# A change to a kernel

A Trainium2 kernel in raw Bass. Each change is traced through the code before it is run; then its result is given, and at the end why.

## The inputs

From the reference program:

~~~python
kernel_name = 'mk_conv_attn_hybrid_d2_conv_nchw512_r4_289ad9'
~~~

The reference program's inputs, by name, type and shape:

~~~text
x: float32 [16, 128, 16, 16]
L0_conv_Wq: float32 [16, 128]
L0_conv_bq: float32 [16]
L0_conv_Wk: float32 [16, 128]
L0_conv_bk: float32 [16]
L0_conv_Wv: float32 [128, 128]
L0_conv_bv: float32 [128]
L0_conv_gamma: float32 [1]
L1_attn_Wq: float32 [128, 128]
L1_attn_Wk: float32 [128, 128]
L1_attn_Wv: float32 [128, 128]
L1_attn_Wo: float32 [128, 128]
L1_ffn_router_w: float32 [128, 8]
L1_ffn_router_b: float32 [8]
L1_ffn_w1: float32 [8, 128, 256]
L1_ffn_b1: float32 [8, 256]
L1_ffn_wg: float32 [8, 256, 256]
L1_ffn_bg: float32 [8, 256]
L1_ffn_wv: float32 [8, 256, 256]
L1_ffn_bv: float32 [8, 256]
L1_ffn_w2: float32 [8, 256, 128]
L1_ffn_b2: float32 [8, 128]
~~~

## The kernel

This version passes the check below. Parts that the changes do not touch are left out, as marked.

~~~python
from contextlib import ExitStack
import concourse.bass as bass
import numpy as np
from concourse import mybir
F32 = mybir.dt.float32
F32R = mybir.dt.float32r
BF16 = mybir.dt.bfloat16
U32 = mybir.dt.uint32
I32 = mybir.dt.int32
ALU = mybir.AluOpType
ACT = mybir.ActivationFunctionType
AX = mybir.AxisListType
B = 16
C = 128
N = 256
P = 128
TPB = N // P
NT = B * TPB
TOK = B * N
KD = 16
H = 8
HD = 16
E = 8
TOP = 2
FF = 256
GN_EPS = 1e-5
LN_EPS = 1e-5
SCALE = 0.25
RING = 3
ROW_RING = 4
STACK = 6 * HD
QROWS = STACK + 3
LOADS = 6
PART = 32
ROW = C + 2
PAIR = 2 * P
SLOTS = TOK + PAIR
MAXT = TOK // PAIR
ST = 39
assert ST >= (TOP * TOK + E * (PAIR - 1)) // PAIR
LANES = 12
WORDS = -(-ST // 8)
ROUTE = 22
GN = ((0, 1), (1, 4), (4, 8), (8, B))
RAMP = 4
LAST_GROUP = RAMP + 1
EXPERT_AT = {2: 4, 3: 5, 4: 7, 5: 9, 6: 12, 7: 16}
SPARE = ST - TOP * TOK // PAIR
PADS = E + SPARE
FIRST_COLS = (("gavg", P), ("ident", P), ("wkv", C + KD), ("wq", KD), ("bkv", C + KD), ("bq", 1), ("gamma", 1))
LATER_COLS = (("lower", P), ("awq", C), ("awk", C), ("awv", C), ("awo", 2 * C), ("rw", E), ("rb", E),
              ("target", 2 * NT), ("prefer", E), ("first_slot", E), ("step", MAXT), ("upto", E * E),
              ("tile_no", ST), ("powers", 8))
N_FIRST = sum(n for _, n in FIRST_COLS)
N_COLS = N_FIRST + sum(n for _, n in LATER_COLS)
def need(eng, sem, items, per=1, cap=None):
    v = items * per
    if isinstance(v, int):
        if cap is not None:
            v = min(v, cap * per)
        if v <= 0:
            return
    eng.wait_ge(sem, v)
def done(eng, sem, images, per=1, extra=0):
    v = images * per + extra
    if isinstance(v, int):
        v = min(v, B * per)
        if v <= 0:
            return
    eng.wait_ge(sem, v)
def waits_after(eng, met, waits, most=None):
# ... lines 72 to 81 left out
    for w, v in zip(waits, values):
        if not isinstance(v, int) or v > 0:
            eng.wait_ge(w[0], v)
def done_after(eng, met, *waits):
    waits_after(eng, met, waits, B)
def need_after(eng, met, *waits):
    waits_after(eng, met, waits)
def part(t, a):
    return t[:, a:6 - a:5 - 2 * a, :]
def halves(t):
    return t[:].rearrange("p (a n) -> p a n", a=2)
def live(b):
    return not isinstance(b, int) or 0 <= b < B
def within(j):
    return not isinstance(j, int) or 0 <= j < ST
def pick(t, i, n=1):
    return t[:, bass.ds(i, n), :].rearrange("p a n -> p (a n)")
def front(b):
    return RAMP <= b < B
def steps(eng, step, last, first=RAMP - 1):
    for t in range(first, last):
        step(t, t % 2)
def expert_words(eng, packed):
    return [eng.value_load(packed[0:1, g:g + 1], min_val=0, max_val=E ** 8 - 1) for g in range(WORDS)]
def expert_of(eng, words, j):
    return eng.snap((words[j // 8] // E ** (j % 8)) % E)
# ... lines 108 to 123 left out
def hybrid_block(nc, x, cols, w1_t, b1, wg, bg, wv, bv2, w2, b2, pad, out):
    ctx = ExitStack()
    with ctx:
        def sb(name, shape, dt=F32):
            return ctx.enter_context(nc.sbuf_tensor(name, shape, dt))
        def ps(name, shape, dt=F32):
            return ctx.enter_context(nc.psum_tensor(name, shape, dt))
        def sem(name):
            return ctx.enter_context(nc.semaphore(name))
        X = sb("X", [P, B, N])
        T = sb("T", [P, NT, C])
        A = sb("A", [P, E, 2 * FF])
# ... lines 136 to 138 left out
        cs = sb("cs", [P, N_COLS])
        idb = sb("idb", [P, P], BF16)
        tri = sb("tri", [P, P], BF16)
        ones = sb("ones", [P, P], BF16)
# ... lines 143 to 159 left out
        ag1 = [sb(f"ag1{p}", [P, TPB, 2]) for p in range(2)]
        nm1 = [sb(f"nm1{p}", [P, TPB]) for p in range(2)]
        ve1 = [sb(f"ve1{p}", [P, TPB]) for p in range(2)]
        rs1 = [sb(f"rs1{p}", [P, TPB]) for p in range(2)]
        nb1 = [sb(f"nb1{p}", [P, TPB]) for p in range(2)]
        tn1 = [sb(f"tn1{p}", [P, TPB, C]) for p in range(2)]
        xnT = [sb(f"xnT{p}", [P, N]) for p in range(2)]
# ... lines 167 to 170 left out
        mrest = [sb(f"mrest{p}", [P, H * TPB]) for p in range(2)]
        mparts = [sb(f"mparts{p}", [P, 3, H * TPB], BF16) for p in range(2)]
        mrow = [sb(f"mrow{p}", [3 * H * TPB, P], BF16) for p in range(2)]
        oT = [sb(f"oT{p}", [P, 16, 32]) for p in range(2)]
        rden = [sb(f"rden{p}", [P, 16]) for p in range(2)]
# ... lines 176 to 224 left out
        MX = [ps(f"MX{i}", [P, 2, N]) for i in range(2)]
        EX = [ps(f"EX{i}", [P, 2, N]) for i in range(2)]
        PV = ps("PV", [P, 2, N])
        W = [ps(f"W{i}", [P, 512]) for i in range(3)]
        scr = nc.dram_tensor("qk_parts", (B, 6, P, N), BF16, kind="Internal").ap()
        slots = nc.dram_tensor("slots", (E * SLOTS + SPARE * PAIR, ROW), F32, kind="Internal").ap()
        res = nc.dram_tensor("res", (TOP * TOK + PADS * PAIR, C), F32, kind="Internal").ap()
# ... lines 232 to 248 left out
        def pair_of_rows(t, flat):
            return t[:].rearrange(flat)[:, 0:2 * ROW].rearrange("p (k c) -> p k c", c=ROW)
# ... lines 251 to 280 left out
        fin = [t[:].rearrange("p r n -> p (r n)").bitcast(F32)[:, 0:B // 2 * N].rearrange("p (b n) -> p b n", n=N)
               for t in (qst, kst)]
        names = """awo_ld one_ld x_ld0 x_ld1 x_ld2 x_ld3 warm_ok f_ld c_ld z_pool z_dve g_bn g_ag g_sq g_m2 g_mm g_all g_sqm g_var
            g_eps g_rstd g_shift idb_ok xn_ok xs_ok kv_mm kv_ok q_mm q_ok vk_mm vk_ok out_mm x1_ok
            t1_mm T_ok bn1 agg1 nm1_ok ve1_ok rs1_ok nb1_ok tn1_ok t2_mm xnT_ok qk_mm hi_ok rest_ok
            mid_ok lo_ok v_mm v_ok vaug_ok parts_st stack_ld mx_mm mx_ok mp0 mr0 mp1 mp2 mT_mm mT_ok
            mrow_ld ex_mm ex_ok pv_mm oT_ok rden_ok onrm_ok ao_ok wo_mm t2_ok bn2 agg2 nm2_ok ve2_ok
            rs2_ok nb2_ok tn2_ok t3_mm x2T_ok rt_mm lg_ok z_cum ones_ok w_ld fold_ld0 fold_ld1 fold_ld2 fold_ld3 fold_ld4 fold_ld5 fold_ld6 fold_ld7 bgv_ld bgvT_mm bgvT_ok
            fold_mm A_ok fbias_mm brow_ok browT_mm bias_ok route lexp_ok rank_mm copy_ok tag_ok gate_ok
            row_st0 row_st1 row_st2 row_st3 cend_ok cnt_mm cnt_ok tab tab_ok pad_st pad2_st slot_ld0 slot_ld1
            slot_ld2 slot_ld3 slot_ld4 slot_ld5 slot_ld6 slot_ld7 slot_ld8 slot_ld9 slot_ld10 slot_ld11 xT_mm xT_ok Ae_ok gate_mm val_mm sg_ok gT_ok
# ... lines 292 to 294 left out
        def pad_slots(eng, experts, pad_ok):
            eng.wait_ge(s["cnt_ok"], 1)
            for e in experts:
                n_e = eng.value_load(cnt_i[0:1, e:e + 1], min_val=0, max_val=TOK)
                eng.dma_start(slots[bass.ds(n_e + e * SLOTS, PAIR), :], pad[e]).then_inc(s[pad_ok], 16)
        def rows_sent(eng, b):
            if b >= 0:
                eng.wait_ge(s[f"row_st{b % ROW_RING}"], 16 * TOP * TPB * (b // ROW_RING + 1))
        block = ctx.enter_context(nc.Block())
        @block.sync
        def _(sp):
            def load_images(g):
                lo, hi = GN[g]
                sp.dma_start(X[:, lo:hi, :], x[lo:hi].rearrange("b c n -> c b n")).then_inc(s[f"x_ld{g}"], 16)
            def load_expert(e):
                if e >= 4:
                    sp.wait_ge(s["xn_ok"], 4 * (e - 3))
                    sp.wait_ge(s["xs_ok"], 4 * (e - 3))
                sp.dma_start(fold_1[e], w1_t[e].rearrange("(k f) d -> f k d", f=P)).then_inc(s[f"fold_ld{e}"], 16)
                for n, w in enumerate((wg, wv)):
                    sp.dma_start(fold_w[e][:, :, n * FF:(n + 1) * FF], w[e].rearrange("(k f) n -> f k n", f=P)
                                 ).then_inc(s[f"fold_ld{e}"], 16)
# ... lines 317 to 328 left out
            def step(t, p):
                b, q = t - 4, p
                if live(b):
                    ring = b % RING if isinstance(b, int) else sp.snap(b % RING)
                    done(sp, s["mT_ok"], b + 1)
                    for part in range(3):
                        d = qst[STACK + part:STACK + part + 1, bass.ds(ring, 1), :]
                        sp.dma_start(d.rearrange("p o (r t) -> p (o r) t", t=P),
                                     mrow[q][part * H * TPB:(part + 1) * H * TPB, :]
                                     ).then_inc(s["mrow_ld"], 16)
                b = t - 2
                if live(b):
                    ring = b % RING if isinstance(b, int) else sp.snap(b % RING)
                    done_after(sp, (s["x_ld0"], 16), (s["parts_st"], b + 1, 16),
                               (s["ex_mm"], b - RING + 1, H))
                    src = scr[bass.ds(b, 1)].rearrange("o a (d h) t -> (o a d) h t", h=H)
# ... lines 345 to 406 left out
                             fin[2 * g // (B // 2)][:, b:b + 2, :]).then_inc(s["out_st"], 16)
            sp.wait_ge(s["out_st"], 16 * B // 2)
        @block.gpsimd
        def _(pool):
            pool.memset(neg_half[:], -0.5).then_inc(s["z_pool"], 1)
            for p in range(2):
                pool.memset(vaug[p][:], 0.0).then_inc(s["z_pool"], 1)
            pool.wait_ge(s["z_pool"], 3)
            for p in range(2):
                pool.memset(vaug[p][:, :, :, HD:HD + 1], 1.0).then_inc(s["z_pool"], 1)
            def group_roots(lo, hi, again):
                pool.wait_ge(s["g_eps"], again + 1)
                pool.tensor_tensor(grstd[:, lo:hi], gvar[:, lo:hi], neg_half[:, lo:hi],
                                   ALU.pow).then_inc(s["g_rstd"], 1)
            group_roots(*GN[0], 0)
            pool.wait_ge(s["z_pool"], 5)
            pool.wait_ge(s["g_rstd"], 1)
            pool.memset(ones[:], 1.0).then_inc(s["ones_ok"], 1)
            met = (s["z_pool"], 5)
            def scatter_rows(b, q, n):
                done_after(pool, met, (s["route"], b + 1, ROUTE), (s["copy_ok"], b + 1),
                           (s["tag_ok"], b + 1), (s["gate_ok"], b + 1))
                for k in range(TPB):
                    pool.indirect_dma_start(
                        out=slots, out_offset=bass.IndirectOffsetOnAxis(ap=dest[q][:, n, k:k + 1], axis=0),
                        in_=rows[b % ROW_RING][:, n, k, :], in_offset=None
                        ).then_inc(s[f"row_st{b % ROW_RING}"], 16)
            def lo_parts(b, q):
                done(pool, s["mid_ok"], b + 1)
                done(pool, s["parts_st"], b - 1, 16)
                pool.tensor_tensor(part(parts[q], 2), halves(rest[q]), part(parts[q], 1),
                                   ALU.subtract).then_inc(s["lo_ok"], 1)
            def root_of_t(b):
                root(b, b % 2, nm1, ve1, rs1, nb1, "nm1_ok", "ve1_ok", "rs1_ok", "nb1_ok", "tn1_ok")
            def step(t, p):
                o = 1 - p
                b, q = t - 5, o
                if live(b):
                    done(pool, s["rden_ok"], b + 1)
                    done(pool, s["ao_ok"], b - 1)
                    pool.tensor_tensor(onrm[q][:].rearrange("p b (g d) -> p g b d", g=2),
                                       oT[q][:, :, 0:HD].rearrange("p (g b) d -> p g b d", g=2),
                                       rden[q][:].rearrange("p (g b o) -> p g b o", g=2, o=1).broadcast_to([P, 2, 8, HD]),
                                       ALU.mult).then_inc(s["onrm_ok"], 1)
                if live(t - 7):
                    scatter_rows(t - 7, o, 0)
                if live(t - 1):
                    lo_parts(t - 1, o)
                if live(t - 7):
                    scatter_rows(t - 7, o, 1)
                b, q = t - 3, o
                if live(b):
                    m = mneg[q][:].rearrange("p h k -> p (h k)")
                    done_after(pool, met, (s["mx_ok"], b + 1, H), (s["mT_mm"], b - 1))
                    pool.tensor_scalar(mparts[q][:, 0, :], m, 1.0, 0.0, ALU.mult, ALU.add).then_inc(s["mp0"], 1)
                    done(pool, s["mp0"], b + 1)
                    pool.tensor_tensor(mrest[q][:], m, mparts[q][:, 0, :], ALU.subtract).then_inc(s["mr0"], 1)
                    done_after(pool, met, (s["mr0"], b + 1))
                    pool.tensor_scalar(mparts[q][:, 1, :], mrest[q][:], 1.0, 0.0, ALU.mult,
                                       ALU.add).then_inc(s["mp1"], 1)
                    done(pool, s["mp1"], b + 1)
                    pool.tensor_tensor(mparts[q][:, 2, :], mrest[q][:], mparts[q][:, 1, :],
                                       ALU.subtract).then_inc(s["mp2"], 1)
                if t == LAST_GROUP:
                    group_roots(*GN[3], 3)
                b, q = t, p
                if front(b):
                    root(b, q, nm1, ve1, rs1, nb1, "nm1_ok", "ve1_ok", "rs1_ok", "nb1_ok", "tn1_ok")
                b, q = t - 5, o
                if live(b):
                    root(b, q, nm2, ve2, rs2, nb2, "nm2_ok", "ve2_ok", "rs2_ok", "nb2_ok", "tn2_ok")
            def root(b, q, nm, ve, rs, nb, nm_ok, ve_ok, rs_ok, nb_ok, used):
                done(pool, s[used], b - 1, TPB)
                done(pool, s[ve_ok], b + 1)
                pool.tensor_tensor(rs[q][:], ve[q][:], neg_half[:, 0:TPB], ALU.pow).then_inc(s[rs_ok], 1)
                done(pool, s[nm_ok], b + 1)
                done(pool, s[rs_ok], b + 1)
                pool.tensor_tensor(nb[q][:], nm[q][:], rs[q][:], ALU.mult).then_inc(s[nb_ok], 1)
            group_roots(*GN[1], 1)
            root_of_t(0)
            lo_parts(0, 0)
            root_of_t(1)
            group_roots(*GN[2], 2)
            root_of_t(2)
            lo_parts(1, 1)
            root_of_t(3)
            steps(pool, step, B + 7)
            for j in range(ST):
                for k in range(2):
                    pool.wait_ge(s["ys_ok"], 2 * j + k + 1)
                    pool.indirect_dma_start(
                        out=res, out_offset=bass.IndirectOffsetOnAxis(ap=target[j % LANES][:, k, :], axis=0),
                        in_=ys[j % 4][:, k, :], in_offset=None).then_inc(s[f"res_st{j % 4}"], 16)
        @block.scalar
        def _(act):
            act.dma_start(cs[:, 0:N_FIRST], cols[:, 0:N_FIRST]).then_inc(s["f_ld"], 16)
            act.wait_ge(s["z_pool"], 1)
            act.activation(warm[:], neg_half[:, 0:1], ACT.Exp).then_inc(s["warm_ok"], 1)
            def head_exp(b, h):
                done(act, s["ex_mm"], b, H, h + 1)
                done(act, s["pv_mm"], b - 1, 2, h // 4 + 1)
                act.activation(prob[:, h, :, :], EX[h % 2][:], ACT.Exp, scale=SCALE).then_inc(s["ex_ok"], 1)
            def norm_x(b, p):
                for g in range(len(GN)):
                    if b == GN[g][0]:
                        act.wait_ge(s["g_shift"], 2 * (g + 1))
                done(act, s["q_mm"], b - 1)
                act.activation(xn[p][:], pick(X, b), ACT.Identity, scale=grstd[:, bass.ds(b, 1)],
                               bias=gshift[:, bass.ds(b, 1)]).then_inc(s["xn_ok"], 1)
            def norm_plus_x(b, p):
                done(act, s["x1_ok"], b - 1)
                act.activation(xs[p][:], pick(X, b), ACT.Identity, scale=grstd1[:, bass.ds(b, 1)],
                               bias=gshift[:, bass.ds(b, 1)]).then_inc(s["xs_ok"], 1)
            def layer_norm(b, q, rs, nb, tn, nb_ok, tn_ok, used):
                done_after(act, (s["c_ld"], 16), (s[nb_ok], b + 1), (s[used], b - 1))
                for k in range(TPB):
                    act.activation(tn[:, k, :], pick(T, TPB * b + k), ACT.Identity, scale=rs[q][:, k:k + 1],
                                   bias=nb[q][:, k:k + 1]).then_inc(s[tn_ok], 1)
            def first_norm(b, q):
                layer_norm(b, q, rs1, nb1, tn1[q], "nb1_ok", "tn1_ok", "t2_mm")
            def normed_columns(b, q):
                done(act, s["t2_mm"], b + 1)
                done(act, s["v_mm"], b - 1)
                act.copy(xnT[q][:], W[0][:, 0:N]).then_inc(s["xnT_ok"], 1)
            def vk_columns(b, q):
                done(act, s["vk_mm"], b + 1)
                done(act, s["out_mm"], b - 1)
                act.activation(vkz[q][0:KD, :], W[1][0:KD, 0:C], ACT.Copy,
                               scale=gamma_c).then_inc(s["vk_ok"], 1)
            def query(b, q, bank):
                done(act, s["q_mm"], b + 1)
                act.activation(qz[q][0:KD, :], bank, ACT.Identity, bias=bq_c).then_inc(s["q_ok"], 1)
            def rows_of_t(b):
                done(act, s["t1_mm"], b + 1)
                act.copy(pick(T, TPB * b, TPB), W[2][:, 0:N]).then_inc(s["T_ok"], 1)
            def hi_parts(b, q):
                done(act, s["qk_mm"], b + 1)
                done(act, s["parts_st"], b - 1, 16)
                act.copy(part(parts[q], 0), halves(W[0])).then_inc(s["hi_ok"], 1)
            def mid_parts(b, q):
                done(act, s["rest_ok"], b + 1)
                act.copy(part(parts[q], 1), halves(rest[q])).then_inc(s["mid_ok"], 1)
            def values(b, bank):
                done(act, s["v_mm"], b + 1)
                done(act, s["vaug_ok"], b - RING + 1)
                act.copy(pick(vring, b % RING), bank).then_inc(s["v_ok"], 1)
            def folded(*experts):
                for e in experts:
                    act.wait_ge(s["fold_mm"], e + 1)
                    act.copy(pick(A, e), (EX[1] if e < 2 else MX[e % 2])[:].rearrange("p a n -> p (a n)")).then_inc(s["A_ok"], 1)
            def step(t, p):
                o = 1 - p
                e = live(t - 4)
                if live(t - 1):
                    first_norm(t - 1, o)
                if t == RAMP - 1:
                    folded(0)
                b, q = t - 6, p
                if live(b):
                    rows_sent(act, b - ROW_RING)
                    layer_norm(b, q, rs2, nb2, rows2[b % ROW_RING], "nb2_ok", "tn2_ok", "t3_mm")
                if live(t - 1):
                    normed_columns(t - 1, o)
                if front(t):
                    vk_columns(t, p)
                b, q = t - 6, p
                if live(b):
                    done(act, s["t3_mm"], b + 1)
                    done(act, s["rt_mm"], b - 1)
                    act.copy(x2T[q][:], W[2][:, 0:N]).then_inc(s["x2T_ok"], 1)
                if live(t - 1):
                    hi_parts(t - 1, o)
                if front(t):
                    query(t, p, W[2][0:KD, 0:N])
                if t < RAMP:
                    norm_x(t + 1, o)
                    norm_plus_x(t + 1, o)
                b, q = t - 6, p
                if live(b):
                    done(act, s["tn2_ok"], b + 1, TPB)
                    r = rows[b % ROW_RING]
                    act.copy(r[:, 1, :, 0:C], r[:, 0, :, 0:C]).then_inc(s["copy_ok"], 1)
                    act.copy(r[:, :, :, C + 1].bitcast(U32), tgt[:, :, bass.ds(TPB * b, TPB)]).then_inc(s["tag_ok"], 1)
                if live(t - 1):
                    mid_parts(t - 1, o)
                b, q = t - 4, p
                if live(b):
                    done(act, s["v_ok"], b + 1)
                    done(act, s["pv_mm"], b - 1, 2)
                    act.copy(vaug[q][:, :, :, 0:HD].rearrange("p k h d -> p (k h) d"),
                             pick(vring, b % RING).rearrange("p (r d) -> p r d", d=HD)
                             ).then_inc(s["vaug_ok"], 1)
                if live(t - 1):
                    values(t - 1, W[2][:, 0:N])
                if t == B + 3:
                    for h in range(3):
                        head_exp(t - 4, h)
                b, q = t - 6, p
                if live(b):
                    done(act, s["route"], b, ROUTE, 1)
                    for k in range(TPB):
                        act.activation(lexp[q][:, k, :], lg[q][:, k, :], ACT.Exp,
                                       bias=lneg[q][:, k, :]).then_inc(s["lexp_ok"], 1)
                if e and t != B + 3:
                    for h in range(3):
                        head_exp(t - 4, h)
                if front(t):
                    rows_of_t(t)
                if e:
                    head_exp(t - 4, 3)
                    head_exp(t - 4, 4)
                if e:
                    head_exp(t - 4, 5)
                if t >= RAMP and live(t + 1):
                    norm_x(t + 1, o)
                if e:
                    head_exp(t - 4, 6)
                if e:
                    head_exp(t - 4, 7)
                if t >= RAMP and live(t + 1):
                    norm_plus_x(t + 1, o)
                if t == RAMP - 1:
                    folded(1)
                b, q = t - 3, o
                if live(b):
                    done(act, s["mT_mm"], b + 1)
                    done(act, s["mrow_ld"], b - 1, 48)
                    act.copy(mrow[q][:], W[2][0:3 * H * TPB, 0:P // 2].bitcast(BF16)).then_inc(s["mT_ok"], 1)
                if t == B + 4:
                    folded(2)
                if t == B + 5:
                    folded(3, 4)
            act.wait_ge(s["f_ld"], 16)
            act.dma_start(cs[:, N_FIRST:], cols[:, N_FIRST:]).then_inc(s["c_ld"], 16)
            norm_x(0, 0)
            norm_plus_x(0, 0)
            spare_q, spare_v = EX[0][0:KD, 0, :], PV[:, 0, :]
            query(0, 0, spare_q)
            vk_columns(0, 0)
            rows_of_t(0)
            norm_x(1, 1)
            first_norm(0, 0)
            normed_columns(0, 0)
            query(1, 1, spare_q)
            vk_columns(1, 1)
            norm_plus_x(1, 1)
            hi_parts(0, 0)
            norm_x(2, 0)
            rows_of_t(1)
            mid_parts(0, 0)
            values(0, spare_v)
            norm_plus_x(2, 0)
            query(2, 0, spare_q)
            vk_columns(2, 0)
            norm_x(3, 1)
            rows_of_t(2)
            norm_plus_x(3, 1)
            first_norm(1, 1)
            query(3, 1, spare_q)
            normed_columns(1, 1)
            vk_columns(3, 1)
            hi_parts(1, 1)
            rows_of_t(3)
            mid_parts(1, 1)
            values(1, spare_v)
            steps(act, step, B + 6)
            pad_slots(act, range(E // 2, E), "pad2_st")
            folded(5, 6, 7)
            act.wait_ge(s["tab_ok"], 2)
            words = expert_words(act, packed)
            act.wait_ge(s["lo_ok"], B)
            act.wait_ge(s["fold_mm"], E)
            act.wait_ge(s["fbias_mm"], E)
            act.wait_ge(s["bias_ok"], 2)
            for j in range(-2, ST + 1):
                i, q = j + 2, j % 2
                if within(i):
                    need(act, s["xT_mm"], i + 1)
                    need(act, s["val_mm"], i - 1)
                    act.copy(xT[q][:], MX[q][:, 0, :]).then_inc(s["xT_ok"], 1)
                i, q = j, j % 2
                if within(i):
# ... lines 689 to 703 left out
            for n, bank in enumerate(banks):
                act.wait_ge(s["fin_mm"], n + 1)
                act.copy(pick(fin[n // 4], 2 * (n % 4), 2), bank).then_inc(s["fin_ok"], 1)
        @block.vector
        def _(dve):
# ... lines 709 to 712 left out
            def channel_stats(lo, hi):
                for b in range(lo, hi):
                    for g in range(len(GN)):
                        if b == GN[g][0]:
                            dve.wait_ge(s[f"x_ld{g}"], 16)
                    dve.bn_stats(gstat[:, b, :], X[:, b, :]).then_inc(s["g_bn"], 1)
            def channel_moments(lo, hi, again):
                dve.wait_ge(s["g_bn"], hi)
                for b in range(lo, hi):
                    dve.bn_aggr(gagg[:, b, :], gstat[:, b, :]).then_inc(s["g_ag"], 1)
                dve.wait_ge(s["g_ag"], hi)
                v = slice(lo, hi)
                dve.tensor_tensor(gtmp[:, v], gagg[:, v, 0], gagg[:, v, 0], ALU.mult).then_inc(s["g_sq"], 1)
                dve.wait_ge(s["g_sq"], again + 1)
                dve.tensor_tensor(gagg[:, v, 1], gagg[:, v, 1], gtmp[:, v], ALU.add).then_inc(s["g_m2"], 1)
            def group_variance(lo, hi, again, means=None):
                v = slice(lo, hi)
                if means is None:
                    means = MX[0][:, 0, 2 * lo:2 * hi]
                dve.wait_ge(s["g_mm"], again + 1)
                dve.tensor_copy(gall[:, v, :].rearrange("p b k -> p (b k)"), means).then_inc(s["g_all"], 1)
                dve.wait_ge(s["g_all"], again + 1)
                dve.tensor_tensor(gtmp[:, v], gall[:, v, 0], gall[:, v, 0], ALU.mult).then_inc(s["g_sqm"], 1)
                dve.wait_ge(s["g_sqm"], again + 1)
                dve.tensor_tensor(gvar[:, v], gall[:, v, 1], gtmp[:, v], ALU.subtract).then_inc(s["g_var"], 1)
                dve.wait_ge(s["g_var"], again + 1)
                dve.tensor_scalar(gvar[:, v], gvar[:, v], GN_EPS, None, ALU.add).then_inc(s["g_eps"], 1)
            def group_scales(lo, hi, again):
                v = slice(lo, hi)
                dve.wait_ge(s["g_rstd"], again + 1)
                dve.scalar_tensor_tensor(gshift[:, v], gall[:, v, 0], -1.0, grstd[:, v], ALU.mult,
                                         ALU.mult).then_inc(s["g_shift"], 1)
                dve.tensor_scalar(grstd1[:, v], grstd[:, v], 1.0, None, ALU.add).then_inc(s["g_shift"], 1)
# ... lines 746 to 749 left out
            dve.wait_ge(s["f_ld"], 16)
            dve.tensor_copy(idb[:], ident).then_inc(s["idb_ok"], 1)
            dve.wait_ge(s["z_cum"], 2)
            def over(v, n):
                return v.broadcast_to([P, v.shape[1], n])
            def along(v, k):
                return v.rearrange("p (o n) -> p o n", o=1).broadcast_to([P, k, v.shape[1]])
            def router(b, q):
                n = [0]
                def did(ins):
                    n[0] += 1
                    ins.then_inc(s["route"], 1)
                def wait():
                    done(dve, s["route"], b, ROUTE, n[0])
                did(dve.tensor_reduce(lneg[q][:], lg[q][:], AX.X, ALU.max, negate=True))
                yield
# ... lines 766 to 802 left out
                dve.tensor_copy(rows[b % ROW_RING][:, :, :, C], gates[q][:].rearrange("p c k o -> p c (k o)")
                                ).then_inc(s["gate_ok"], 1)
                assert n[0] == ROUTE - 4
                yield
            def send_to_slots(b, q):
                done(dve, s["rank_mm"], b + 1)
                dve.tensor_tensor(slot[q][:], W[2][:, 0:TPB * E].rearrange("p (k e) -> p k e", k=TPB),
                                  along(first_slot, TPB), ALU.add).then_inc(s["route"], 1)
                done(dve, s["route"], b, ROUTE, ROUTE - 3)
                for c in range(2):
                    dve.tensor_tensor(pickd[q][:, c], onehot[q][:, c], slot[q][:], ALU.mult).then_inc(s["route"], 1)
                rows_sent(dve, b - 2)
                done(dve, s["route"], b, ROUTE, ROUTE - 1)
                with nc.allow_low_precision(reason="slots are whole numbers, summed in float32"):
                    dve.tensor_reduce(dest[q][:].rearrange("p c k -> p (c k)"),
                                      pickd[q][:].rearrange("p c k e -> p (c k) e"), AX.X,
                                      ALU.add).then_inc(s["route"], 1)
            met = (s["x_ld0"], 16)
            def row_max(b, p, c):
                k, pair = c // 4, c % 4
                done(dve, s["mx_mm"], b, H, c + 1)
                if c == 0:
                    done(dve, s["mp2"], b - 1)
                dve.tensor_reduce(mneg[p][:, 2 * pair:2 * pair + 2, k], MX[c % 2][:], AX.X, ALU.max,
                                  negate=True).then_inc(s["mx_ok"], 1)
            def stats(b, q, st, ag, ve, nm, ready, bn, agg, ve_ok, nm_ok, used, route):
                done_after(dve, met, (s[ready], b + 1))
                for k in range(TPB):
                    dve.bn_stats(st[q][:, k, :], pick(T, TPB * b + k)).then_inc(s[bn], 1)
                next(route, None)
                for k in range(TPB):
                    done_after(dve, met, (s[used], b - 1), (s[bn], b, TPB, k + 1))
                    dve.bn_aggr(ag[q][:, k, :], st[q][:, k, :]).then_inc(s[agg], 1)
                next(route, None)
                done(dve, s[agg], b + 1, TPB)
                dve.tensor_scalar(ve[q][:], ag[q][:, :, 1], LN_EPS, None, ALU.add).then_inc(s[ve_ok], 1)
                dve.tensor_scalar(nm[q][:], ag[q][:, :, 0], -1.0, None, ALU.mult).then_inc(s[nm_ok], 1)
            def key_values(b, q):
                done(dve, s["kv_mm"], b + 1)
                done(dve, s["vk_mm"], b - 1)
                dve.tensor_tensor(kvT[q][:], W[1][:, 0:TPB * (C + KD)].rearrange("p (k n) -> p k n", k=TPB),
                                  bkv_b.rearrange("p (o n) -> p o n", o=1).broadcast_to([P, TPB, C + KD]),
                                  ALU.add).then_inc(s["kv_ok"], 1)
            def first_sum(b, q):
                done(dve, s["out_mm"], b + 1)
                done(dve, s["xs_ok"], b + 1)
                done(dve, s["t1_mm"], b - 1)
                dve.tensor_tensor(x1[q][:], W[1][:, 0:N], xs[q][:], ALU.add).then_inc(s["x1_ok"], 1)
            def first_stats(b, q, route):
                stats(b, q, st1, ag1, ve1, nm1, "T_ok", "bn1", "agg1", "ve1_ok", "nm1_ok", "nb1_ok", route)
            def remainder(b, q):
                done(dve, s["hi_ok"], b + 1)
                done(dve, s["lo_ok"], b - 1)
                dve.tensor_tensor(halves(rest[q]), halves(W[0]), part(parts[q], 0),
                                  ALU.subtract).then_inc(s["rest_ok"], 1)
            def bias_rows(i):
                dve.wait_ge(s["lo_ok"], B)
                dve.wait_ge(s["fbias_mm"], 4 * i + 4)
                dve.tensor_copy(brow[i], EX[i][:].rearrange("p a n -> p (a n)")).then_inc(s["brow_ok"], 1)
            def bias_columns(i):
                dve.wait_ge(s["browT_mm"], i + 1)
                v = EX[i][:].rearrange("p a n -> p (a n)").rearrange("p (e m r) -> p e m r", e=E // 2, r=32)
                dve.tensor_tensor(bias[:, 4 * i:4 * i + 4, :].rearrange("p e (n k) -> p e n k", n=2),
                                  v[:, :, :, 0].rearrange("p e (n k) -> p e n k", n=2),
                                  bgv[:, 4 * i:4 * i + 4], ALU.add).then_inc(s["bias_ok"], 1)
            def step(t, p):
                o = 1 - p
                m = live(t - 3)
                def row_maxima(*cs):
                    if m:
                        for c in cs:
                            row_max(t - 3, o, c)
                row_maxima(0)
                if front(t):
                    key_values(t, p)
                if live(t - 7):
# ... lines 879 to 882 left out
                if live(b):
                    done(dve, s["pv_mm"], b + 1, 2)
                    done(dve, s["onrm_ok"], b - 1)
                    dve.transpose(oT[q][:].rearrange("p a r -> p (a r)"),
                                  PV[:].rearrange("p a n -> p (a n)")).then_inc(s["oT_ok"], 1)
                    done(dve, s["oT_ok"], b + 1)
                    dve.reciprocal(rden[q][:], oT[q][:, :, HD]).then_inc(s["rden_ok"], 1)
                if t == B + 3:
                    dve.wait_ge(s["bgvT_mm"], 1)
                    dve.tensor_copy(bgvT[:], MX[1][:, 0, 0:4 * E]).then_inc(s["bgvT_ok"], 1)
                    dve.wait_ge(s["bgvT_ok"], 1)
                row_maxima(1, 2)
                b, q = t - 5, o
                if live(b):
                    done(dve, s["onrm_ok"], b + 1)
                    done(dve, s["wo_mm"], b - 1)
                    dve.transpose(ao[q][:],
                                  onrm[q][:].rearrange("p a r -> p (a r)")).then_inc(s["ao_ok"], 1)
                if live(t - 1):
                    remainder(t - 1, o)
                if t == LAST_GROUP:
                    group_variance(*GN[3], 3, W[1][:, 0:2 * (B - GN[3][0])])
                b, q = t - 6, p
                if live(b):
                    done(dve, s["rt_mm"], b + 1)
                    dve.tensor_tensor(lg[q][:], W[1][:, 0:TPB * E].rearrange("p (k e) -> p k e", k=TPB),
                                      along(rb_b, TPB), ALU.add).then_inc(s["lg_ok"], 1)
                    done(dve, s["lg_ok"], b + 1)
                    route = router(b, q)
                else:
                    route = iter(())
                def maximum(c):
                    next(route, None)
                    row_maxima(c)
                    next(route, None)
                next(route, None)
                row_maxima(3, 4)
                if front(t):
                    first_sum(t, p)
                if t == LAST_GROUP + 1:
                    group_scales(*GN[3], 3)
                maximum(5)
                next(route, None)
                b, q = t - 5, o
                if live(b):
                    done(dve, s["wo_mm"], b + 1)
                    dve.tensor_tensor(pick(T, TPB * b, TPB), pick(T, TPB * b, TPB), W[0][:, 0:N],
                                      ALU.add).then_inc(s["t2_ok"], 1)
                maximum(6)
                next(route, None)
                maximum(7)
                if front(t):
                    first_stats(t, p, route)
                b, q = t - 5, o
                if live(b):
                    stats(b, q, st2, ag2, ve2, nm2, "t2_ok", "bn2", "agg2", "ve2_ok", "nm2_ok", "nb2_ok", route)
                if t in (LAST_GROUP - 2, LAST_GROUP - 1):
                    lo, hi = GN[3]
                    channel_stats(*((lo, (lo + hi) // 2), ((lo + hi) // 2, hi))[t - LAST_GROUP + 2])
                if t == LAST_GROUP - 1:
                    channel_moments(*GN[3], 3)
                for _ in route:
                    pass
                if t == B + 4:
                    bias_rows(0)
            key_values(0, 0)
            channel_stats(*GN[1])
            channel_moments(*GN[1], 1)
            first_sum(0, 0)
            group_variance(*GN[1], 1)
            first_stats(0, 0, iter(()))
            group_scales(*GN[1], 1)
            key_values(1, 1)
            channel_stats(*GN[2])
            first_sum(1, 1)
            remainder(0, 0)
            key_values(2, 0)
            first_stats(1, 1, iter(()))
            first_sum(2, 0)
            channel_moments(*GN[2], 2)
            key_values(3, 1)
            group_variance(*GN[2], 2)
            first_stats(2, 0, iter(()))
            group_scales(*GN[2], 2)
            first_sum(3, 1)
            remainder(1, 1)
            first_stats(3, 1, iter(()))
            dve.wait_ge(s["c_ld"], 16)
            dve.tensor_copy(tri[:], col["lower"]).then_inc(s["idb_ok"], 1)
            steps(dve, step, B + 7)
            n_tab = [0]
            def tab(ins):
                n_tab[0] += 1
                ins.then_inc(s["tab"], 1)
                dve.wait_ge(s["tab"], n_tab[0])
            dve.tensor_tensor(cend[:], cum[1][:, 1], mask[1][:, 1], ALU.add).then_inc(s["cend_ok"], 1)
            dve.wait_ge(s["cnt_mm"], 1)
            dve.wait_ge(s["pv_mm"], 2 * B)
            tab(dve.tensor_copy(cnt[:], W[0][:, 0:E]))
            dve.tensor_copy(cnt_i[:], cnt[:]).then_inc(s["cnt_ok"], 1)
            tab(dve.tensor_tensor(cmp_, cnt[:].rearrange("p (e o) -> p e o", o=1).broadcast_to([P, E, MAXT]),
                                  along(slot_step, E), ALU.is_gt))
            tab(dve.tensor_reduce(tiles_e[:], cmp_, AX.X, ALU.add))
            tab(dve.tensor_tensor(upto[:], along(tiles_e[:], E), upto_c.rearrange("p (a b) -> p a b", a=E),
# ... lines 987 to 1038 left out
        def _(pe):
            def group_means(lo, hi, again, means=None):
                pe.wait_ge(s["g_m2"], again + 1)
                if means is None:
                    means = MX[0][:, 0, 2 * lo:2 * hi]
                pe.matmul(means, gavg, gagg[:, lo:hi, :].rearrange("p b k -> p (b k)"),
                          start=True, stop=True).then_inc(s["g_mm"], 1)
# ... lines 1046 to 1048 left out
            def stack(t, b, h, lo=0, n=N, rows=STACK):
                v = t[0:rows, bass.ds(b % RING, 1), h * N + lo:h * N + lo + n]
                return v.rearrange("p o n -> p (o n)")
            def max_scores(b, c):
                k, pair = c // 4, c % 4
                if c == 0:
                    done(pe, s["stack_ld"], b + 1, 16 * LOADS)
                done(pe, s["mx_ok"], b, H, c - 1)
                if b == 0 and c == 0:
                    pe.wait_ge(s["g_all"], 3)
                for u in range(2):
                    h = 2 * pair + u
                    mm = pe.matmul(MX[c % 2][:, u, :], stack(qst, b, h, k * P, P), stack(kst, b, h),
                                   start=True, stop=True)
                mm.then_inc(s["mx_mm"], 1)
            def exp_scores(b, h):
                if h == 0:
                    done(pe, s["mrow_ld"], b + 1, 48)
                done(pe, s["ex_ok"], b, H, h - 1)
                for k in range(TPB):
                    mm = pe.matmul(EX[h % 2][:, k, :], stack(kst, b, h, k * P, P, QROWS),
                                   stack(qst, b, h, rows=QROWS), start=True, stop=True)
                mm.then_inc(s["ex_mm"], 1)
            def weigh(b, q, g):
                if g == 0:
                    done(pe, s["vaug_ok"], b + 1)
                    done(pe, s["oT_ok"], b)
                done(pe, s["ex_ok"], b, H, 4 * g + 4)
                for k in range(TPB):
                    for j in range(4):
                        mm = pe.matmul(PV[32 * j:32 * j + 32, g, :], vaug[q][:, k, 4 * g + j, :],
                                       prob[:, 4 * g + j, k, :], start=(k == 0), stop=(k == TPB - 1))
                mm.then_inc(s["pv_mm"], 1)
            def key_values(b, q):
                done(pe, s["xn_ok"], b + 1)
                done(pe, s["x1_ok"], b)
                for k in range(TPB):
                    mm = pe.matmul(W[1][:, k * (C + KD):(k + 1) * (C + KD)], xn[q][:, k * P:(k + 1) * P],
                                   wkv, start=True, stop=True)
                mm.then_inc(s["kv_mm"], 1)
            def query(b, q, bank):
                if b < RAMP:
                    done(pe, s["q_ok"], b)
                pe.matmul(bank, wq, xn[q][:], start=True, stop=True).then_inc(s["q_mm"], 1)
            def value_by_key(b, q):
                done(pe, s["kv_ok"], b + 1)
                for k in range(TPB):
                    mm = pe.matmul(W[1][0:KD, 0:C], kvT[q][:, k, C:C + KD], kvT[q][:, k, 0:C],
                                   start=(k == 0), stop=(k == TPB - 1))
                mm.then_inc(s["vk_mm"], 1)
            def conv_output(b, q):
                done(pe, s["vk_ok"], b + 1)
                done(pe, s["q_ok"], b + 1)
                pe.matmul(W[1][:, 0:N], vkz[q][:], qz[q][:], start=True, stop=True).then_inc(s["out_mm"], 1)
            def rows_of_t(b, q):
                done(pe, s["x1_ok"], b + 1)
                if b < RAMP:
                    done(pe, s["T_ok"], b)
                for k in range(TPB):
                    mm = pe.transpose(W[2][:, k * P:(k + 1) * P], x1[q][:, k * P:(k + 1) * P], ident)
                mm.then_inc(s["t1_mm"], 1)
            def normed_columns(b, q):
                done(pe, s["tn1_ok"], b + 1, TPB)
                for k in range(TPB):
                    mm = pe.transpose(W[0][:, k * P:(k + 1) * P], tn1[q][:, k, :], ident)
                mm.then_inc(s["t2_mm"], 1)
            def query_keys(b, q):
                done(pe, s["xnT_ok"], b + 1)
                pe.matmul(W[0][:, 0:N], awq, xnT[q][:], start=True, stop=True)
                pe.matmul(W[0][:, N:2 * N], awk, xnT[q][:], start=True, stop=True).then_inc(s["qk_mm"], 1)
            def values(b, q, bank):
                if b < RAMP:
                    done(pe, s["v_ok"], b)
                for k in range(TPB):
                    mm = pe.matmul(bank[:, k * C:(k + 1) * C], xnT[q][:, k * P:(k + 1) * P], awv,
                                   start=True, stop=True)
                mm.then_inc(s["v_mm"], 1)
            def projection(b, q):
                done(pe, s["ao_ok"], b + 1)
                done(pe, s["rest_ok"], b + 5)
                done(pe, s["t2_ok"], b)
                for k in range(TPB):
                    mm = pe.matmul(W[0][:, k * C:(k + 1) * C], ao[q][:, k * P:(k + 1) * P], awo[:],
                                   start=True, stop=True)
                mm.then_inc(s["wo_mm"], 1)
# ... lines 1134 to 1141 left out
                        pe.wait_ge(s["A_ok"], max(2, e - 1))
                    if e == 3:
                        pe.wait_ge(s["bgvT_ok"], 1)
                bank = EX[1] if early else MX[e % 2]
                mm = pe.matmul(bank[:].rearrange("p a n -> p (a n)"), fold_1[e][:, k, :], fold_w[e][:, k, :],
                               start=(k == 0), stop=(k == FF // P - 1))
                if k == FF // P - 1:
                    mm.then_inc(s["fold_mm"], 1)
            def fold_whole(*experts):
                for e in experts:
                    for k in range(FF // P):
                        fold(e, k)
            def fold_bias(*experts):
                for e in experts:
                    pe.wait_ge(s[f"fold_ld{e}"], 48)
                    pe.wait_ge(s["ex_ok"], B * H)
                    i, at = e // 4, e % 4 * P
                    for k in range(FF // P):
                        for n in range(4):
                            mm = pe.matmul(EX[i][32 * n:32 * n + 32].rearrange("p a n -> p (a n)")[:, at:at + P],
                                           b1c[:, e, k:k + 1].broadcast_to([P, 32]),
                                           fold_w[e][:, k, n * P:(n + 1) * P],
                                           start=(k == 0), stop=(k == FF // P - 1))
                    mm.then_inc(s["fbias_mm"], 1)
            def bias_to_columns(i):
                pe.wait_ge(s["brow_ok"], i + 1)
                for n in range(4):
                    mm = pe.transpose(EX[i][:].rearrange("p a n -> p (a n)")[:, n * P:(n + 1) * P],
                                      brow[i][:, n * P:(n + 1) * P], ident)
                mm.then_inc(s["browT_mm"], 1)
            def step(t, p):
                o = 1 - p
                def maxima(*cs):
                    if live(t - 3):
                        for c in cs:
                            max_scores(t - 3, c)
                def exps(*hs):
                    if live(t - 4):
                        for h in hs:
                            exp_scores(t - 4, h)
                maxima(0)
                if front(t):
                    key_values(t, p)
                if t == RAMP:
                    pe.wait_ge(s["z_pool"], 5)
                    pe.wait_ge(s["one_ld"], 16)
                    pe.wait_ge(s["ones_ok"], 1)
                    pe.wait_ge(s["idb_ok"], 2)
                    pe.wait_ge(s["A_ok"], 2)
                    pe.wait_ge(s["awo_ld"], 16 * 8)
                b, q = t - 4, p
                if live(b):
                    done_after(pe, (s["c_ld"], 16), (s["mp2"], b + 1), (s["T_ok"], t), (s["v_ok"], t - 1))
                    pe.transpose(W[2][0:3 * H * TPB, 0:P // 2].bitcast(BF16),
                                 mparts[q][:].rearrange("p a r -> p (a r)"), idb[:]).then_inc(s["mT_mm"], 1)
                if live(t - 5):
                    weigh(t - 5, o, 1)
                b, q = t - 7, o
                if live(b):
                    done(pe, s["route"], b, ROUTE, ROUTE - 4)
                    done(pe, s["T_ok"], t)
                    done(pe, s["mT_ok"], t - 3)
                    pe.matmul(W[2][:, 0:TPB * E], tri[:], mask[q][:].rearrange("p k e -> p (k e)"),
                              start=True, stop=False)
                    pe.matmul(W[2][:, 0:TPB * E], ones[:], cum[q][:].rearrange("p k e -> p (k e)"),
                              start=False, stop=True).then_inc(s["rank_mm"], 1)
                if live(t - 1):
                    done(pe, s["t2_ok"], t - 5)
                    normed_columns(t - 1, o)
                maxima(1)
                if front(t):
                    value_by_key(t, p)
                maxima(2)
                b, q = t - 6, p
                if live(b):
                    done(pe, s["tn2_ok"], b + 1, TPB)
                    done(pe, s["T_ok"], t)
                    done(pe, s["mT_ok"], t - 3)
                    done(pe, s["route"], t - 7, ROUTE, ROUTE - 3)
                    for k in range(TPB):
                        mm = pe.transpose(W[2][:, k * P:(k + 1) * P], rows2[b % ROW_RING][:, k, :], ident)
                    mm.then_inc(s["t3_mm"], 1)
                if t == B + 4:
                    fold(2, 0)
                if t == B + 3:
                    pe.wait_ge(s["bgv_ld"], 48)
                    pe.wait_ge(s["mx_ok"], B * H)
                    pe.transpose(MX[1][:, 0, 0:4 * E], bgvr[:], ident[0:4 * E, 0:4 * E]).then_inc(s["bgvT_mm"], 1)
                if live(t - 1):
                    query_keys(t - 1, o)
                if front(t):
                    done(pe, s["x2T_ok"], t - 5)
                    done(pe, s["T_ok"], t)
                    done(pe, s["mT_ok"], t - 3)
                    query(t, p, W[2][0:KD, 0:N])
                if t == LAST_GROUP:
                    done(pe, s["vk_ok"], t + 1)
                    group_means(*GN[3], 3, W[1][:, 0:2 * (B - GN[3][0])])
                b, q = t - 6, p
                if live(b):
                    done(pe, s["x2T_ok"], b + 1)
                    done(pe, s["vk_ok"], t + 1)
                    done(pe, s["x1_ok"], t)
                    for k in range(TPB):
                        mm = pe.matmul(W[1][:, k * E:(k + 1) * E], x2T[q][:, k * P:(k + 1) * P], rw,
                                       start=True, stop=True)
                    mm.then_inc(s["rt_mm"], 1)
                if t == B + 4:
                    fold(2, 1)
                    projection(t - 5, o)
                    fold_bias(*range(E))
                if t == B + 5:
                    bias_to_columns(0)
                    bias_to_columns(1)
                    fold_whole(3, 4)
                maxima(3)
                if live(t - 1):
                    done(pe, s["q_ok"], t + 1)
                    done(pe, s["x2T_ok"], t - 5)
                    if t == RAMP - 1:
                        pe.wait_ge(s["T_ok"], RAMP)
                    values(t - 1, o, W[2][:, 0:N])
                maxima(4)
                exps(0)
                if front(t):
                    done(pe, s["lg_ok"], t - 5)
                    if t == LAST_GROUP:
# ... lines 1269 to 1275 left out
                maxima(6)
                if front(t):
                    done(pe, s["v_ok"], t)
                    rows_of_t(t, p)
                exps(3)
# ... lines 1281 to 1295 left out
            query(1, 1, spare_q)
            pe.wait_ge(s["c_ld"], 16)
            normed_columns(0, 0)
            value_by_key(1, 1)
# ... lines 1300 to 1373 left out
def kernel(**inputs):
# ... lines 1375 to 1378 left out
    def by_head(w):
        return w.T.reshape(C, H, HD).transpose(0, 2, 1).reshape(C, C)
# ... lines 1381 to 1399 left out
    for name, v in arrays.items():
        arrays[name] = v = np.ascontiguousarray(v)
        aps[name] = nc.dram_tensor(f"in_{name}", v.shape, mybir.dt.from_np(v.dtype), kind="ExternalInput").ap()
    out = nc.dram_tensor("out_0_dram", (B, C, N), F32, kind="ExternalOutput").ap()
# ... lines 1404 to 1407 left out
~~~

## The check

Each version is built for the chip and then run in the instruction-level simulator with its race detector on. The run must end, and the outputs must be finite and agree with the reference within bounds. A version can fail by a data race, a semaphore race, a deadlock, NaN or inf, wrong values, a read of memory that it has not written, or a refusal by the build. The simulator fills memory that was never written with NaN and refuses most reads of bytes that still belong to an earlier tile. The race detector takes semaphore waits and drains, with what follows from them, as order. Queue order serves between TensorE's matmuls and transposes, except in the row-tile case below; on another engine it does not order a compute instruction's write after an earlier compute instruction's read, whatever the distance. It also counts as data races, when nothing orders them, two engines on one PSUM bank and 32-partition quadrant, reads included; two matmuls from different row tiles of one tiling mode into one bank and quadrant; and two Pool instructions in which different Q7 cores both read or both write the same 16 partitions, the cores being counted from each operand's start partition. A wait on an engine's compute instruction covers its earlier compute instructions. Most reads of SBUF or PSUM bytes last written under another tensor's name are refused, padding included.

## Change 1, to the kernel above

~~~diff
--- before.py
+++ after.py
@@ -454,6 +454,9 @@
                     lo_parts(t - 1, o)
                 if live(t - 7):
                     scatter_rows(t - 7, o, 1)
+                b, q = t, p
+                if front(b):
+                    root(b, q, nm1, ve1, rs1, nb1, "nm1_ok", "ve1_ok", "rs1_ok", "nb1_ok", "tn1_ok")
                 b, q = t - 3, o
                 if live(b):
                     m = mneg[q][:].rearrange("p h k -> p (h k)")
@@ -469,9 +472,6 @@
                                        ALU.subtract).then_inc(s["mp2"], 1)
                 if t == LAST_GROUP:
                     group_roots(*GN[3], 3)
-                b, q = t, p
-                if front(b):
-                    root(b, q, nm1, ve1, rs1, nb1, "nm1_ok", "ve1_ok", "rs1_ok", "nb1_ok", "tn1_ok")
                 b, q = t - 5, o
                 if live(b):
                     root(b, q, nm2, ve2, rs2, nb2, "nm2_ok", "ve2_ok", "rs2_ok", "nb2_ok", "tn2_ok")
@@ -561,6 +561,11 @@
                     first_norm(t - 1, o)
                 if t == RAMP - 1:
                     folded(0)
+                b, q = t - 4, p
+                if live(b):
+                    done(act, s["mT_mm"], b + 1)
+                    done(act, s["mrow_ld"], b - 1, 48)
+                    act.copy(mrow[q][:], W[2][0:3 * H * TPB, 0:P // 2].bitcast(BF16)).then_inc(s["mT_ok"], 1)
                 b, q = t - 6, p
                 if live(b):
                     rows_sent(act, b - ROW_RING)
@@ -627,11 +632,6 @@
                     norm_plus_x(t + 1, o)
                 if t == RAMP - 1:
                     folded(1)
-                b, q = t - 3, o
-                if live(b):
-                    done(act, s["mT_mm"], b + 1)
-                    done(act, s["mrow_ld"], b - 1, 48)
-                    act.copy(mrow[q][:], W[2][0:3 * H * TPB, 0:P // 2].bitcast(BF16)).then_inc(s["mT_ok"], 1)
                 if t == B + 4:
                     folded(2)
                 if t == B + 5:
@@ -930,9 +930,9 @@
                                       ALU.add).then_inc(s["t2_ok"], 1)
                 maximum(6)
                 next(route, None)
-                maximum(7)
                 if front(t):
                     first_stats(t, p, route)
+                maximum(7)
                 b, q = t - 5, o
                 if live(b):
                     stats(b, q, st2, ag2, ve2, nm2, "t2_ok", "bn2", "agg2", "ve2_ok", "nm2_ok", "nb2_ok", route)
@@ -1189,11 +1189,6 @@
                     pe.wait_ge(s["idb_ok"], 2)
                     pe.wait_ge(s["A_ok"], 2)
                     pe.wait_ge(s["awo_ld"], 16 * 8)
-                b, q = t - 4, p
-                if live(b):
-                    done_after(pe, (s["c_ld"], 16), (s["mp2"], b + 1), (s["T_ok"], t), (s["v_ok"], t - 1))
-                    pe.transpose(W[2][0:3 * H * TPB, 0:P // 2].bitcast(BF16),
-                                 mparts[q][:].rearrange("p a r -> p (a r)"), idb[:]).then_inc(s["mT_mm"], 1)
                 if live(t - 5):
                     weigh(t - 5, o, 1)
                 b, q = t - 7, o
@@ -1209,6 +1204,12 @@
                     done(pe, s["t2_ok"], t - 5)
                     normed_columns(t - 1, o)
                 maxima(1)
+                b, q = t - 4, p
+                if live(b):
+                    done_after(pe, (s["c_ld"], 16), (s["mp2"], b + 1), (s["T_ok"], t), (s["v_ok"], t - 1))
+                    done(pe, s["route"], t - 7, ROUTE, ROUTE - 3)
+                    pe.transpose(W[2][0:3 * H * TPB, 0:P // 2].bitcast(BF16),
+                                 mparts[q][:].rearrange("p a r -> p (a r)"), idb[:]).then_inc(s["mT_mm"], 1)
                 if front(t):
                     value_by_key(t, p)
                 maxima(2)
~~~

### Trace

1. The hunks in order.
- Pool `step`: `root(b, q, nm1, ...)` for image t moves above the `mparts` block for t-3. It touches rs1, nb1, mparts, mrest and semaphores rs1_ok, nb1_ok, mp0 to mp2.
- Pool: the old `root` lines go.
- Act `step`: the copy of W[2] into `mrow` (mT_ok) now sits near the start of step t with b = t-4, q = p.
- Act: the old copy at the end of step t, with b = t-3, q = o, goes.
- DVE: `maximum(7)` moves below `first_stats(t, p, route)`. It touches MX[1], mneg, mx_ok and T's statistics.
- PE: the `mparts` transpose into W[2] (mT_mm) leaves its place ahead of `weigh(t-5)`.
- PE: it returns after `normed_columns(t-1)` and `maxima(1)`, with an added wait `done(pe, s["route"], t - 7, ROUTE, ROUTE - 3)`.

2. Pool. `root` for t=4 waits `ve1_ok` 5 and `nm1_ok` 5 from DVE's `first_stats(4)`. Does that run ahead of something DVE needs from Pool? Image 1's `mparts` now follow it. DVE's `row_max` at c == 0 asks `done(dve, s["mp2"], b - 1)`; in step 4 (b=1) that is 0, and in step 5 (b=2) it is 1. Image 0's mp2 was made in Pool's step 3, where `front(3)` is false. No cycle closes here.

3. DVE. `first_stats(4)` waits T_ok 5, which Act's `rows_of_t(4)` gives after PE's `rows_of_t`. PE reaches that after `maxima(6)`; max_scores c=6 waits mx_ok b*8+5, and DVE has issued c=0..6 before `first_stats`. Thus T does not wait on c=7. The extra `next` calls only drain the route generator sooner; its `wait()` counts increments of `route`. Part of `router` is left out.

4. Act copy. Image indices: the old end of step t-1 used b=(t-1)-3=t-4, and q = o of step t-1 equals p of step t. The same image and buffer are used. Act now waits `mT_mm` t-3 after `first_norm(t-1)`. PE reaches that transpose after `normed_columns(t-1)`, which needs tn1_ok from `first_norm(t-1)`, already issued. At t=4 Act waits mT_mm 1; PE needs mp2 1, T_ok 4 and v_ok 3. Act's T_ok 4 and v_ok 3 come from the prologue and step 3. That works. `mrow` reuse remains under `done(act, s["mrow_ld"], b - 1, 48)`.

5. The transpose writes W[2]. Which readers of W[2] must be finished? Act's `rows_of_t(t-1)` is covered by T_ok t, `values(t-2)` by v_ok t-1. The rank result of t-7, read by DVE's `send_to_slots`, now precedes the transpose in PE order; the added wait at (t-7)*22+19 covers its first instruction, the W[2] read. At t=6 the value is -3 and no wait is issued. Operand shapes and dtypes are unchanged.

6. Which PE waits between the old place and the new one relied on the transpose being issued already? The unchanged rank block for b = t-7 stands between them:
`done(pe, s["T_ok"], t)` then `done(pe, s["mT_ok"], t - 3)` and the matmul into `W[2][:, 0:TPB * E]`.
mT_ok is incremented once per image by the Act copy. Value t-3 means images 0..t-4 are copied, and image t-4 is the one whose transpose now comes later in the same step.

7. By hand. At t=4, 5, 6 `live(t - 7)` is false, so the block is skipped; PE issues transposes 0, 1, 2, leaving mT_mm = 3. Act copies them, leaving mT_ok = 3. At t=6 the router transpose asks mT_ok 3, after transpose 2 has been issued: that wait is met. At t=7, `live(0)` holds. PE asks `done(pe, s["mT_ok"], 4)`: min(4, 16) = 4, a real wait. Act's fourth copy (b=3) asks `done(act, s["mT_mm"], 4)`. mT_mm reaches 4 only with the transpose of b=3, which PE issues after the rank matmuls, `normed_columns(6)` and `maxima(1)`.

8. Can another increment break the cycle? The printed code increments mT_ok only at the moved Act copy and mT_mm only at the moved transpose. Each engine's waits are taken in its program order, so PE cannot reach the transpose. In the old order the transpose preceded the rank block, which made the wait satisfiable. PE's loop call is left out, but Act's `steps(act, step, B + 6)` and DVE's `steps(dve, step, B + 7)` pass through t=7, and DVE needs `rank_mm` for image 0.

9. Remaining waits: `query` and the x2T transpose ask mT_ok t-3 after the new place, and are satisfiable. No race stands out in steps 4 to 6, since those mT_ok waits guard W[2] after each transpose.

10. Weighing: the one fault is certain on every schedule. At t=7 PE waits for Act's mT_ok 4 while Act waits for PE's mT_mm 4. The forecast is a hang, met before any output is written.

Verdict before the run: it deadlocks (chance of passing: 2 in 100).

### Result

The version deadlocked.

~~~text
DeadlockException: Deadlock detected!
simulate(): machine quiescent with 13 timeline(s) still parked — deadlock:
  Core 0: PE waits for ACT, ACT waits for PE.
  Core 0: PE is stuck at I-8581 (Matmult, kernel.py:1199): mT_ok (Sem161) is 3 and must be >= 4. ACT I-2461 (TensorCopy, kernel.py:568) would add 1, but comes 1 instruction after I-2460, where ACT is stuck; 12 more instructions would add to it.
  Core 0: ACT is stuck at I-2460 (EventSemaphore, just before kernel.py:568): mT_mm (Sem160) is 3 and must be >= 4. PE I-8595 (Matmult, kernel.py:1211) would add 1, but comes 9 instructions after I-8581, where PE is stuck; 12 more instructions would add to it.
  Core 0: PL is stuck at I-1183 (EventSemaphore, just before kernel.py:447): rden_ok (Sem167) is 2 and must be >= 3. DVE I-4930 (Reciprocal, kernel.py:889) would add 1, but comes 6 instructions after I-4920, where DVE is stuck; 13 more instructions w
~~~

## Trying a fix

Steps 6 to 8 found this: mT_ok (Sem161) 3 of 4 at PE line 1199 and mT_mm (Sem160) 3 of 4 at ACT line 568. The moved transpose follows the unchanged rank wait, which must now ask for t - 4, through image t-5. The PL line is cut.

~~~diff
--- before.py
+++ after.py
@@ -1196,5 +1196,5 @@
                     done(pe, s["route"], b, ROUTE, ROUTE - 4)
                     done(pe, s["T_ok"], t)
-                    done(pe, s["mT_ok"], t - 3)
+                    done(pe, s["mT_ok"], t - 4)
                     pe.matmul(W[2][:, 0:TPB * E], tri[:], mask[q][:].rearrange("p k e -> p (k e)"),
                               start=True, stop=False)
~~~

At t=7 PE then needs mT_ok 3, already reached, and proceeds to the fourth transpose. The risk is the W[2] read by values once T_ok is capped: at t=17 the preceding weigh waits for exponentials that Act issues after that read, so it is covered. The later mT_ok waits still guard the moved transpose. Left-out lines and a hidden second fault leave some doubt. Chance of passing: 86 in 100.

The patched version passed the check.

The run confirms that the version ends with correct outputs and no reported race; the patched version was not run on a chip. The patch cures the fault: PE no longer waits for a copy that needs a later PE instruction. It gives up no part of the change and adds no order. The waits for t - 3 before the x2T transpose and `query` follow the moved transpose and need no mending.

## Why change 1 failed

A wait must not need an increment that depends on a later instruction of the waiting engine. The rule comes from the code and the message. Before the change the transpose stood ahead of the rank block, so the same wait could be met. A chip would hang too (not run); the Trainium skill's page "Debugging Trainium Hangs" lists unsatisfiable semaphore waits as a cause.

The trace in hindsight. Steps 6 to 8 decided it and hold. Step 3 speaks of "the extra `next` calls"; the hunk adds none, it only moves `maximum(7)` with its two calls behind `first_stats`. Step 3 noted that part of `router` is left out, and step 8 that PE's loop call is; the message settles that PE reaches the rank block. The first run stopped before it could answer step 5's race question; the patched version keeps the moved transpose and its added wait, and passes.

To carry over. When a producer is moved later in an engine's program, recompute every semaphore wait on that engine between its old and new place, and ask whether the count includes an increment that now depends on the moved instruction. Start at the first trip in which the block between them is live.
